# A change to a kernel

A Trainium2 kernel in raw Bass. Each change is traced through the code before it is run; then its result is given, and at the end why.

## The inputs

From the reference program:

~~~python
kernel_name = 'mk_dlrm_tower_d1_rec_r8_c0af91'
~~~

The reference program's inputs, by name, type and shape:

~~~text
dense_ctx: float32 [1024, 16]
ids: int32 [1024, 39]
tbl_0: float32 [1000, 16]
tbl_1: float32 [12500, 16]
tbl_2: float32 [1250, 16]
tbl_3: float32 [12500, 16]
tbl_4: float32 [12500, 16]
tbl_5: float32 [125000, 16]
tbl_6: float32 [1250, 16]
tbl_7: float32 [1000, 16]
tbl_8: float32 [1000, 16]
tbl_9: float32 [1250, 16]
tbl_10: float32 [12500, 16]
tbl_11: float32 [1000, 16]
tbl_12: float32 [125000, 16]
tbl_13: float32 [1000, 16]
tbl_14: float32 [12500, 16]
tbl_15: float32 [1000, 16]
tbl_16: float32 [12500, 16]
tbl_17: float32 [12500, 16]
tbl_18: float32 [12500, 16]
tbl_19: float32 [1000, 16]
tbl_20: float32 [125000, 16]
tbl_21: float32 [1250, 16]
tbl_22: float32 [12500, 16]
tbl_23: float32 [12500, 16]
tbl_24: float32 [125000, 16]
tbl_25: float32 [1250, 16]
tbl_26: float32 [12500, 16]
tbl_27: float32 [12500, 16]
tbl_28: float32 [125000, 16]
tbl_29: float32 [125000, 16]
tbl_30: float32 [12500, 16]
tbl_31: float32 [1000, 16]
tbl_32: float32 [1250, 16]
tbl_33: float32 [1250, 16]
tbl_34: float32 [12500, 16]
tbl_35: float32 [12500, 16]
tbl_36: float32 [12500, 16]
tbl_37: float32 [1250, 16]
tbl_38: float32 [12500, 16]
W_top1: float32 [272, 512]
b_top1: float32 [512]
W_top2: float32 [512, 256]
b_top2: float32 [256]
W_top3: float32 [256, 1]
L0_rec_W1: float32 [128, 39, 39]
L0_rec_b1: float32 [128]
L0_rec_W2: float32 [128, 128, 39]
L0_rec_b2: float32 [128]
~~~

## The kernel

This version passes the check below.

~~~python
from contextlib import ExitStack
import numpy as np
import concourse.bass as bass
from concourse import mybir
F32 = mybir.dt.float32
F32R = mybir.dt.float32r
I32 = mybir.dt.int32
ALU = mybir.AluOpType
ACT = mybir.ActivationFunctionType
AX = mybir.AxisListType
P = 128
B, M, D = 1024, 39, 16
S = 128
NCTX, N1, N2 = 16, 512, 256
DC = 4
CH = DC * P
TILES = B // P
CPT = D // DC
CHUNKS = TILES * CPT
CTS = CHUNKS * DC
KP = 3
EARLY = 32
ROW = D * P
Z_GROUPS = (range(0, 1), range(1, 4), range(4, 7))
NF = 7
NK = M // 2 + 1
F_ROWS = [M * min(KP, NK - KP * t) for t in range(NF)]
MB = 4
NB = -(-M // MB)
BANK_M = [range(MB * k, min(MB * k + MB, M)) for k in range(NB)]
A_BANKS = (0, 2, 4, 6, 8)
V_BANKS = tuple(k for k in range(NB) if k not in A_BANKS)
NA, NV = len(A_BANKS), len(V_BANKS)
V_BEFORE = [sum(len(BANK_M[k]) for k in V_BANKS[:i]) for i in range(NV + 1)]
VM = V_BEFORE[NV]
GB = DC * NB
MAKE_AT = (1, 4, 7, 10, 13, 16, 19)
CONTRACT_AT = (7, 10, 13, 16, 19, 22, 25)
X1_AT = 27
X1L_AT = 31
P1_AT = 34
P1_FOLD_AT = 38
LIFT_AT = (10, 15)
LIFT_COPY_AT = (12, 17)
REP_AT = 26
MERGE_AT = (22, 27, 29)
FOLD_AT = 36
BATCHES = (range(0, 4), range(4, 7))
BATCH_IN = (17, 29)
MLP_AT = (2, 4, 9, 14, 19, 24, 30, 36)
MLP_UNITS = (1, 3, 3, 3, 3, 4, 4, 2)
MLP_STEPS = len(MLP_AT)
RING = 5
P_RING = 3
E_SLOTS = 3
def pair_weights(w1):
    w1 = np.asarray(w1)
    ahead = np.zeros((P, NF, S), w1.dtype)
    back = np.zeros((P, NF, S), w1.dtype)
    for t in range(NF):
        for k in range(KP * t, min(KP * t + KP, NK)):
            for h in range(M):
                p = (k - KP * t) * M + h
                ahead[p, t] = w1[:, h, (h + k) % M]
                if k:
                    back[p, t] = w1[:, (h + k) % M, h]
    return ahead, back
def build(nc, dram, tables, out):
    with ExitStack() as ctx:
        def sb(name, shape, dt=F32):
            return ctx.enter_context(nc.sbuf_tensor(name, shape, dt))
        def ps(name, shape, dt=F32):
            return ctx.enter_context(nc.psum_tensor(name, shape, dt))
        def sem(name):
            return ctx.enter_context(nc.semaphore(name))
        w2h = sb("w2h", [P, M * S], F32R)
        w2l = sb("w2l", [P, M * S], F32R)
        w1 = sb("w1", [P, NF, S])
        wt1 = sb("wt1", [P, 3, N1])
        wt2 = sb("wt2", [P, N1 // P, N2])
        wt3 = sb("wt3", [P, N2 // P])
        bias1 = sb("bias1", [P, 1])
        b2_row = sb("b2_row", [P, S])
        biast1 = sb("biast1", [P, N1 // P])
        biast2 = sb("biast2", [P, N2 // P])
        ident_f = sb("ident_f", [P, P])
        ctx_t = sb("ctx_t", [P, B])
        idx = sb("idx", [P, TILES, M], I32)
        emb = sb("emb", [P, E_SLOTS, M * D])
        e_t = sb("e_t", [P, 5, P])
        z = sb("z", [P, 2, NF + 1, CH])
        x1h = sb("x1h", [P, 2, CH], F32R)
        x1l = sb("x1l", [P, 2, CH], F32R)
        p1acc = sb("p1acc", [P, CH])
        prod = sb("prod", [P, P_RING, NA, CH])
        tree = sb("tree", [P, 2, NA * 2 * S])
        a_sum = sb("a_sum", [P, 2, DC, S])
        acc = sb("acc", [P, 2, 2, DC, S])
        t_sum = sb("t_sum", [P, DC, S])
        p2acc = sb("p2acc", [P, DC, S])
        p1 = sb("p1", [P, B])
        p2 = sb("p2", [P, 4, S])
        p2t = sb("p2t", [P, CH])
        h1 = sb("h1", [P, N1 // P, CH])
        h2 = sb("h2", [P, N2 // P, CH])
        y = sb("y", [1, B])
        w2_f = prod[:, :, :, :].rearrange("p r a n -> p (r a n)")[:, 0:M * S]
        w1_back = tree[:, :, :].rearrange("p r n -> p (r n)")[:, 0:NF * S]
        e_rep = ps("e_rep", [P, CH])
        l1_acc = ps("l1_acc", [P, CH])
        misc = ps("misc", [P, CH])
        bank = ps("bank", [P, RING, CH])
        tail1 = [e_rep[:, 0:P], l1_acc[:, 0:P], misc[:, 0:P], bank[:, 0, 0:P]]
        tail_t, tail3 = bank[:, 1, 0:P], bank[:, 1, 0:P]
        tail2 = [bank[:, 2, 0:P], bank[:, 3, 0:P]]
        back_stage = bank[:, 3:5, :].rearrange("p r n -> p (r n)")[:, 0:NF * S]
        e_rows = [nc.dram_tensor(f"e_rows{r}", ((M + NK - 1) * ROW,), F32) for r in range(2)]
        in_idx0, in_idx, in_ident = sem("in_idx0"), sem("in_idx"), sem("in_ident")
        in_w1, in_w2, in_small = sem("in_w1"), sem("in_w2"), sem("in_small")
        in_emb = [sem(f"in_emb{s}") for s in range(E_SLOTS)]
        out_done = sem("out_done")
        in_late = [sem(f"in_late{s}") for s in range(E_SLOTS)]
        in_rep = [sem(f"in_rep{r}") for r in range(2)]
        et_stored = [sem(f"et_stored{r}") for r in range(2)]
        in_z = [[sem(f"in_z{r}_{k}") for k in range(len(Z_GROUPS))] for r in range(2)]
        back_staged, w1_summed = sem("back_staged"), sem("w1_summed")
        w2h_cast, w2_staged, w2l_made = sem("w2h_cast"), sem("w2_staged"), sem("w2l_made")
        lifted, et_ready, rep_ready = sem("lifted"), sem("et_ready"), sem("rep_ready")
        f_made, f_used = sem("f_made"), sem("f_used")
        x1_relu, x1h_done, x1l_done, l1_free = sem("x1_relu"), sem("x1h_done"), sem("x1l_done"), sem("l1_free")
        p1_done = sem("p1_done")
        bank_ready, a_free, v_step = sem("bank_ready"), sem("a_free"), sem("v_step")
        in_sum = [sem(f"in_sum{r}") for r in range(2)]
        sum3, sum2, sum1, sum0 = sem("sum3"), sem("sum2"), sem("sum1"), sem("sum0")
        sum_first = sem("sum_first")
        merge_step, p2_done = sem("merge_step"), sem("p2_done")
        mlp_mm, mlp_act = sem("mlp_mm"), sem("mlp_act")
        tail_mm, tail_act = sem("tail_mm"), sem("tail_act")
        def wait(eng, s, value):
            if value > 0:
                eng.wait_ge(s, value)
        W2_PIECES = [(CH * k, min(CH * k + CH, M * S)) for k in range(NB)]
        def gathers_before(ct):
            return min((TILES - 1) * M, -(-M * (ct + 9) // 16))
        def wait_early(eng, tile):
            eng.wait_ge(in_emb[tile % E_SLOTS], 16 * EARLY * (tile // E_SLOTS + 1))
        def wait_late(eng, tile):
            eng.wait_ge(in_late[tile % E_SLOTS], 16 * (M - EARLY) * (tile // E_SLOTS + 1))
        def v_steps(ct, i):
            return ct * VM + V_BEFORE[i]
        def wait_bank_free(eng, n):
            ct, k = divmod(n - RING, NB)
            if n < RING:
                return
            if k in A_BANKS:
                eng.wait_ge(a_free, ct * NA + A_BANKS.index(k) + 1)
            else:
                eng.wait_ge(v_step, v_steps(ct, V_BANKS.index(k) + 1))
        block = ctx.enter_context(nc.Block())
        @block.sync
        def _(sp):
            sp.dma_start(idx[:, 0, :], dram["ids"][0:P, :]).then_inc(in_idx0, 16)
            sp.dma_start(ident_f[:, :], dram["ident"]).then_inc(in_ident, 16)
            sp.dma_start(w1_back, dram["w1_back"].rearrange("p t s -> p (t s)")).then_inc(in_w1, 16)
            sp.dma_start(w1[:, :, :], dram["w1_ahead"]).then_inc(in_w1, 16)
            sp.dma_start(idx[:, 1:, :], dram["ids"][P:, :].rearrange("(t p) f -> p t f", p=P)).then_inc(in_idx, 16)
            for g in range(3):
                a, b = 13 * g * S, 13 * (g + 1) * S
                sp.dma_start(w2_f[:, a:b], dram["w2"][:, a:b]).then_inc(in_w2, 16)
            sp.dma_start(bias1[:, :], dram["b1"]).then_inc(in_small, 16)
            sp.dma_start(b2_row[:, :], dram["b2"]).then_inc(in_small, 16)
            sp.dma_start(wt1[:, 0:2, :], dram["W_top1"][0:2 * S, :].rearrange("(k p) n -> p k n", p=P)
                         ).then_inc(in_small, 16)
            sp.dma_start(wt1[0:NCTX, 2, :], dram["W_top1"][2 * S:, :]).then_inc(in_small, 16)
            sp.dma_start(ctx_t[0:NCTX, :], dram["ctx_t"]).then_inc(in_small, 16)
            sp.dma_start(wt2[:, :, :], dram["W_top2"].rearrange("(k p) n -> p k n", p=P)).then_inc(in_small, 16)
            sp.dma_start(wt3[:, :], dram["W_top3"]).then_inc(in_small, 16)
            sp.dma_start(biast1[:, :], dram["b_top1"]).then_inc(in_small, 16)
            sp.dma_start(biast2[:, :], dram["b_top2"]).then_inc(in_small, 16)
            def rows_at(tile, f, ap):
                return bass.AP(tensor=e_rows[tile % 2], offset=f * ROW, ap=ap)
            def store_rows(tile):
                r = tile % 2
                if tile >= 2:
                    for k in range(len(Z_GROUPS)):
                        sp.wait_ge(in_z[1][k], 48 * 2 * (tile - 1))
                    sp.wait_ge(in_rep[1], 48 * 2 * (tile - 1))
                sp.wait_ge(et_ready, 2 * tile + 1)
                sp.dma_start(rows_at(tile, 0, [[P, P], [8 * ROW, 4], [1, P]]), e_t[:, 0:4, :]).then_inc(et_stored[r], 16)
                sp.dma_start(rows_at(tile, M, [[P, P], [8 * ROW, 2], [1, P]]), e_t[:, 0:2, :]).then_inc(et_stored[r], 16)
                sp.dma_start(rows_at(tile, M + 16, [[P, 48], [1, P]]), e_t[0:48, 2, :]).then_inc(et_stored[r], 16)
                sp.wait_ge(et_ready, 2 * tile + 2)
                sp.dma_start(rows_at(tile, 32, [[P, 112], [1, P]]), e_t[0:112, 4, :]).then_inc(et_stored[r], 16)
            def load_shifted(f):
                tile, q = divmod(f, CPT)
                r = f % 2
                sp.wait_ge(et_stored[tile % 2], 64 * (tile // 2 + 1))
                wait(sp, f_used, NF * (f - 1))
                wait(sp, rep_ready, f - 1)
                def piece(h, t, n):
                    return bass.AP(tensor=e_rows[tile % 2], offset=(KP * t + h) * ROW + q * CH,
                                   ap=[[ROW, M], [KP * ROW, n], [1, CH]])
                for h in range(KP):
                    first = bass.AP(tensor=e_rows[tile % 2], offset=q * CH, ap=[[ROW, M], [1, CH]])
                    sp.dma_start(z[h * M:(h + 1) * M, r, NF, :], first).then_inc(in_rep[r], 16)
                for k, ts in enumerate(Z_GROUPS):
                    for h in range(KP):
                        n = sum(KP * t + h < NK for t in ts)
                        sp.dma_start(z[h * M:(h + 1) * M, r, ts[0]:ts[0] + n, :], piece(h, ts[0], n)
                                     ).then_inc(in_z[r][k], 16)
            def store(i):
                a, b = BATCHES[i][0] * P, (BATCHES[i][-1] + 1) * P
                sp.wait_ge(mlp_act, MLP_STEPS * (i + 1))
                sp.dma_start(out[a:b, :].rearrange("n o -> o n"), y[0:1, a:b]).then_inc(out_done, 16)
            for f in range(CHUNKS):
                if f % CPT == 0:
                    store_rows(f // CPT)
                load_shifted(f)
                if f == BATCH_IN[0] + 5:
                    store(0)
            store(1)
            sp.wait_ge(tail_act, 8)
            sp.dma_start(out[B - P:, :].rearrange("n o -> o n"), y[0:1, B - P:]).then_inc(out_done, 16)
            sp.wait_ge(out_done, 16 * 3)
        @block.gpsimd
        def _(pool):
            def gather(n):
                tile, f = divmod(n, M)
                if f == 0 and tile == 0:
                    pool.wait_ge(in_idx0, 16)
                if f == 0 and tile == 1:
                    pool.wait_ge(in_idx, 16)
                if f == 0 and tile >= E_SLOTS:
                    last = (tile - E_SLOTS + 1) * CPT * DC
                    pool.wait_ge(v_step, v_steps(last, 0))
                    pool.wait_ge(a_free, last * NA)
                    pool.wait_ge(lifted, (tile - E_SLOTS + 1) * 2)
                nc.gpsimd.indirect_dma_start(
                    out=emb[:, tile % E_SLOTS, f * D:(f + 1) * D], out_offset=None, in_=tables[f],
                    in_offset=bass.IndirectOffsetOnAxis(ap=idx[:, tile, f:f + 1], axis=0),
                ).then_inc((in_emb if f < EARLY else in_late)[tile % E_SLOTS], 16)
            def products(ct):
                return prod[:, ct % P_RING, :, :].rearrange("p a n -> p (a n)")
            def add_by_transfer(ct):
                pool.wait_ge(a_free, (ct + 1) * NA)
                half = 2 * NA * S
                nc.gpsimd.dma_start(products(ct)[:, 0:half], products(ct)[:, half:2 * half], accum_op=ALU.add
                                    ).then_inc(in_sum[ct % 2], 16)
            def add_first(ct):
                half = 2 * NA * S
                pool.wait_ge(a_free, (ct + 1) * NA)
                nc.gpsimd.tensor_tensor(products(ct)[:, 0:half], products(ct)[:, 0:half], products(ct)[:, half:2 * half],
                                        ALU.add).then_inc(sum_first, 1)
            def add_quarters(ct):
                n = NA * S
                if ct < CTS - 1:
                    pool.wait_ge(in_sum[ct % 2], 16 * (ct // 2 + 1))
                else:
                    pool.wait_ge(sum_first, 1)
                wait(pool, sum0, ct - 1)
                if ct == 0:
                    pool.wait_ge(w1_summed, 1)
                nc.gpsimd.tensor_tensor(tree[:, ct % 2, 0:n], products(ct)[:, 0:n], products(ct)[:, n:2 * n], ALU.add
                                        ).then_inc(sum3, 1)
            def add_inner(ct):
                pool.wait_ge(sum3, ct + 1)
                t = tree[:, ct % 2, :]
                n = NA // 2 * S
                nc.gpsimd.tensor_tensor(t[:, 0:n], t[:, 0:n], t[:, n:2 * n], ALU.add).then_inc(sum2, 1)
            def add_pair(ct):
                pool.wait_ge(sum2, ct + 1)
                t = tree[:, ct % 2, :]
                nc.gpsimd.tensor_tensor(t[:, 0:S], t[:, 0:S], t[:, S:2 * S], ALU.add).then_inc(sum1, 1)
            def add_last(ct):
                pool.wait_ge(sum1, ct + 1)
                c, j = divmod(ct, DC)
                if j == 0:
                    wait(pool, merge_step, 3 * (c - 1))
                t = tree[:, ct % 2, :]
                last = (NA - 1) * S if NA % 2 else 2 * S
                nc.gpsimd.tensor_tensor(a_sum[:, c % 2, j, :], t[:, 0:S], t[:, last:last + S], ALU.add).then_inc(sum0, 1)
            for n in range(M):
                gather(n)
            begun = M
            for ct in range(CTS):
                for n in range(begun, M + gathers_before(ct)):
                    gather(n)
                begun = max(begun, M + gathers_before(ct))
                if ct < CTS - 1:
                    add_by_transfer(ct)
                if ct:
                    add_quarters(ct - 1)
                if ct > 1:
                    add_pair(ct - 2)
                if ct:
                    add_inner(ct - 1)
                if ct > 1:
                    add_last(ct - 2)
            add_pair(CTS - 2)
            add_last(CTS - 2)
            add_first(CTS - 1)
            add_quarters(CTS - 1)
            add_inner(CTS - 1)
            add_pair(CTS - 1)
            add_last(CTS - 1)
        @block.scalar
        def _(act):
            act.wait_ge(in_w1, 32)
            nc.scalar.copy(back_stage, w1_back).then_inc(back_staged, 1)
            for k, (a, b) in enumerate(W2_PIECES):
                act.wait_ge(in_w2, 16 * 3)
                nc.scalar.copy(w2h[:, a:b], w2_f[:, a:b]).then_inc(w2h_cast, 1)
                wait(act, w2l_made, k - 2)
                nc.scalar.copy(bank[:, k % 3, 0:b - a], w2_f[:, a:b]).then_inc(w2_staged, 1)
            act.wait_ge(in_small, 16 * 9)
            def copy_lifted(tile, half):
                act.wait_ge(lifted, 2 * tile + half + 1)
                if tile and not half:
                    act.wait_ge(et_stored[(tile - 1) % 2], 64 * ((tile - 1) // 2 + 1))
                if half:
                    nc.scalar.copy(e_t[0:112, 4, :], misc[0:112, 0:P]).then_inc(et_ready, 1)
                else:
                    nc.scalar.copy(e_t[:, 0:4, :], misc[:, :].rearrange("p (k n) -> p k n", k=4)).then_inc(et_ready, 1)
            def copy_rep(f):
                act.wait_ge(in_rep[f % 2], 48 * (f // 2 + 1))
                wait(act, f_made, NF * f)
                nc.scalar.copy(e_rep[0:KP * M, :], z[0:KP * M, f % 2, NF, :]).then_inc(rep_ready, 1)
            def end_layer1(f):
                act.wait_ge(f_used, NF * (f + 1))
                nc.scalar.activation(l1_acc[:, :], l1_acc[:, :], ACT.Relu, bias=bias1[:, 0:1]).then_inc(x1_relu, 1)
                act.wait_ge(x1_relu, f + 1)
                wait(act, bank_ready, (f - 1) * GB)
                nc.scalar.copy(x1h[:, f % 2, :], l1_acc[:, :]).then_inc(x1h_done, 1)
            def scale_bank(ct, i):
                k, tile, d = A_BANKS[i], ct // (CPT * DC), ct % D
                act.wait_ge(bank_ready, ct * NB + k + 1)
                if i == 0:
                    wait(act, sum3, ct - P_RING + 1)
                    wait_early(act, tile)
                    wait_late(act, tile)
                for n, m in enumerate(BANK_M[k]):
                    last = nc.scalar.activation(prod[:, ct % P_RING, i, n * S:(n + 1) * S],
                                                bank[:, (ct * NB + k) % RING, n * S:(n + 1) * S], ACT.Copy,
                                                scale=emb[:, tile % E_SLOTS, m * D + d:m * D + d + 1])
                last.then_inc(a_free, 1)
            def mlp(i, step):
                tiles = BATCHES[i]
                n = P * len(tiles)
                act.wait_ge(mlp_mm, MLP_STEPS * i + step + 1)
                if step == 0:
                    nc.scalar.copy(p2t[:, 0:n], misc[:, 0:n]).then_inc(mlp_act, 1)
                elif step < 5:
                    nc.scalar.activation(h1[:, step - 1, 0:n], misc[:, 0:n], ACT.Relu, bias=biast1[:, step - 1:step]
                                         ).then_inc(mlp_act, 1)
                elif step < 7:
                    nc.scalar.activation(h2[:, step - 5, 0:n], misc[:, 0:n], ACT.Relu, bias=biast2[:, step - 5:step - 4]
                                         ).then_inc(mlp_act, 1)
                else:
                    a = tiles[0] * P
                    nc.scalar.copy(y[0:1, a:a + n], misc[0:1, 0:n]).then_inc(mlp_act, 1)
            def mlp_tail():
                act.wait_ge(tail_mm, 1)
                nc.scalar.copy(p2t[:, 0:P], tail_t).then_inc(tail_act, 1)
                for o in range(4):
                    act.wait_ge(tail_mm, 2 + o)
                    nc.scalar.activation(h1[:, o, 0:P], tail1[o], ACT.Relu, bias=biast1[:, o:o + 1]
                                         ).then_inc(tail_act, 1)
                for o in range(2):
                    act.wait_ge(tail_mm, 6 + o)
                    nc.scalar.activation(h2[:, o, 0:P], tail2[o], ACT.Relu, bias=biast2[:, o:o + 1]
                                         ).then_inc(tail_act, 1)
                act.wait_ge(tail_mm, 8)
                nc.scalar.copy(y[0:1, B - P:], tail3[0:1, :]).then_inc(tail_act, 1)
            copy_lifted(0, 0)
            copy_lifted(0, 1)
            copy_rep(0)
            for c in range(-1, CHUNKS):
                f = c + 1
                for g in range(GB):
                    if f < CHUNKS and g == X1_AT:
                        end_layer1(f)
                    if c >= 0 and c % CPT == 2 and c // CPT + 1 < TILES and g in LIFT_COPY_AT:
                        copy_lifted(c // CPT + 1, LIFT_COPY_AT.index(g))
                    if f + 1 < CHUNKS and g == REP_AT:
                        copy_rep(f + 1)
                    if c in BATCH_IN:
                        for step in range(MLP_STEPS):
                            if g == MLP_AT[step] + MLP_UNITS[step]:
                                mlp(BATCH_IN.index(c), step)
                    if c >= 0 and g % NB in A_BANKS:
                        scale_bank(c * DC + g // NB, A_BANKS.index(g % NB))
            mlp_tail()
        @block.vector
        def _(dve):
            dve.wait_ge(back_staged, 1)
            nc.vector.tensor_tensor(w1[:, :, :].rearrange("p t s -> p (t s)"),
                                    w1[:, :, :].rearrange("p t s -> p (t s)"), back_stage, ALU.add
                                    ).then_inc(w1_summed, 1)
            for k, (a, b) in enumerate(W2_PIECES):
                dve.wait_ge(w2_staged, k + 1)
                nc.vector.tensor_tensor(w2l[:, a:b], bank[:, k % 3, 0:b - a], w2h[:, a:b].bitcast(F32), ALU.subtract
                                        ).then_inc(w2l_made, 1)
            def make_f(f, t):
                rows = F_ROWS[t]
                dve.wait_ge(rep_ready, f + 1)
                for k, ts in enumerate(Z_GROUPS):
                    if t == ts[0]:
                        dve.wait_ge(in_z[f % 2][k], 48 * (f // 2 + 1))
                nc.vector.tensor_tensor(z[0:rows, f % 2, t, :], e_rep[0:rows, :], z[0:rows, f % 2, t, :], ALU.mult
                                        ).then_inc(f_made, 1)
            def make_x1l(f):
                dve.wait_ge(x1h_done, f + 1)
                nc.vector.tensor_tensor(x1l[:, f % 2, :], l1_acc[:, :], x1h[:, f % 2, :].bitcast(F32), ALU.subtract
                                        ).then_inc(x1l_done, 1)
            def sum_p1(f):
                tile, q = divmod(f, CPT)
                if q == 0:
                    wait(dve, p1_done, tile)
                    nc.vector.tensor_copy(p1acc[:, :], l1_acc[:, :]).then_inc(l1_free, 1)
                    return
                dve.wait_ge(l1_free, f)
                nc.vector.tensor_tensor(p1acc[:, :], p1acc[:, :], l1_acc[:, :], ALU.add).then_inc(l1_free, 1)
            def fold_p1(tile):
                dve.wait_ge(l1_free, CPT * (tile + 1))
                nc.vector.tensor_reduce(p1[:, tile * P:(tile + 1) * P], p1acc[:, :].rearrange("p (d b) -> p b d", d=DC),
                                        AX.X, ALU.add).then_inc(p1_done, 1)
            def scale_add_bank(ct, i):
                k, tile, d = V_BANKS[i], ct // (CPT * DC), ct % D
                c, j = divmod(ct, DC)
                dve.wait_ge(bank_ready, ct * NB + k + 1)
                if i == 0:
                    wait(dve, merge_step, 3 * (c - 1))
                    wait_early(dve, tile)
                    wait_late(dve, tile)
                for n, m in enumerate(BANK_M[k]):
                    step = V_BEFORE[i] + n
                    src = bank[:, (ct * NB + k) % RING, n * S:(n + 1) * S]
                    scale = emb[:, tile % E_SLOTS, m * D + d:m * D + d + 1]
                    dst = acc[:, c % 2, step % 2, j, :]
                    if step >= 2:
                        dve.wait_ge(v_step, ct * VM + step - 1)
                    if step == 1:
                        nc.vector.tensor_scalar(dst, src, scale, None, ALU.mult).then_inc(v_step, 1)
                    else:
                        nc.vector.scalar_tensor_tensor(dst, src, scale, dst if step else b2_row[:, :],
                                                       ALU.mult, ALU.add).then_inc(v_step, 1)
            def merge(c, n, a=0, b=DC, first=0):
                tile, q = divmod(c, CPT)
                step = 3 * c + first
                wait(dve, merge_step, step + n)
                if n == 0:
                    dve.wait_ge(v_step, v_steps(4 * c + b, 0))
                    nc.vector.tensor_tensor(t_sum[:, a:b, :], acc[:, c % 2, 0, a:b, :], acc[:, c % 2, 1, a:b, :], ALU.add
                                            ).then_inc(merge_step, 1)
                if n == 1:
                    dve.wait_ge(sum0, 4 * c + b)
                    nc.vector.tensor_tensor(t_sum[:, a:b, :], t_sum[:, a:b, :], a_sum[:, c % 2, a:b, :], ALU.add
                                            ).then_inc(merge_step, 1)
                if n == 2 and q == 0:
                    wait(dve, p2_done, tile)
                    nc.vector.tensor_scalar(p2acc[:, a:b, :], t_sum[:, a:b, :], 0.0, None, ALU.max
                                            ).then_inc(merge_step, 1)
                if n == 2 and q > 0:
                    nc.vector.scalar_tensor_tensor(p2acc[:, a:b, :], t_sum[:, a:b, :], 0.0, p2acc[:, a:b, :],
                                                   ALU.max, ALU.add).then_inc(merge_step, 1)
            def fold_p2(tile):
                dve.wait_ge(merge_step, 3 * CPT * (tile + 1) + (3 if tile == TILES - 1 else 0))
                if tile == BATCHES[1][0]:
                    dve.wait_ge(mlp_mm, 1)
                if tile == TILES - 1:
                    dve.wait_ge(mlp_mm, MLP_STEPS + 1)
                nc.vector.tensor_reduce(p2[:, tile % 4, :], p2acc[:, :, :].rearrange("p c s -> p s c"), AX.X, ALU.add
                                        ).then_inc(p2_done, 1)
            dve.wait_ge(in_small, 16 * 9)
            for c in range(-1, CHUNKS):
                f = c + 1
                for g in range(GB):
                    if c >= 0 and g % NB in V_BANKS:
                        scale_add_bank(c * DC + g // NB, V_BANKS.index(g % NB))
                    if f < CHUNKS and g in MAKE_AT:
                        make_f(f, MAKE_AT.index(g))
                    if f < CHUNKS and g == X1L_AT:
                        make_x1l(f)
                    if f < CHUNKS and g == P1_AT:
                        sum_p1(f)
                    if f < CHUNKS and f % CPT == CPT - 1 and g == P1_FOLD_AT:
                        fold_p1(f // CPT)
                    if c >= 1 and g in MERGE_AT:
                        merge(c - 1, MERGE_AT.index(g))
                    if c >= CPT and c % CPT == 0 and g == FOLD_AT:
                        fold_p2(c // CPT - 1)
            for n in range(3):
                merge(CHUNKS - 1, n, 0, DC - 1)
            for n in range(3):
                merge(CHUNKS - 1, n, DC - 1, DC, 3)
            fold_p2(TILES - 1)
        @block.tensor
        def _(pe):
            pe.wait_ge(in_ident, 16)
            def lift(tile, half):
                slot = tile % E_SLOTS
                if half:
                    wait_late(pe, tile)
                    pe.wait_ge(et_ready, 2 * tile + 1)
                    nc.tensor.transpose(misc[0:112, 0:P], emb[:, slot, 4 * P:], ident_f[:, :]).then_inc(lifted, 1)
                    return
                wait_early(pe, tile)
                wait(pe, et_ready, 2 * tile)
                wait(pe, mlp_act, MLP_STEPS * sum(c < CPT * tile - 2 for c in BATCH_IN))
                for k in range(4):
                    last = nc.tensor.transpose(misc[:, k * P:(k + 1) * P], emb[:, slot, k * P:(k + 1) * P],
                                               ident_f[:, :])
                last.then_inc(lifted, 1)
            def contract(f, t):
                rows = F_ROWS[t]
                pe.wait_ge(f_made, NF * f + t + 1)
                if t == 0:
                    pe.wait_ge(w1_summed, 1)
                    wait(pe, l1_free, f)
                    wait(pe, x1l_done, f)
                nc.tensor.matmul(l1_acc[:, :], w1[0:rows, t, :], z[0:rows, f % 2, t, :],
                                 start=(t == 0), stop=(t == NF - 1)).then_inc(f_used, 1)
            def layer2_bank(c, j, k):
                ct = c * DC + j
                if j == 0 and k == 0:
                    if c == 0:
                        pe.wait_ge(w2l_made, NB)
                    pe.wait_ge(x1l_done, c + 1)
                n = ct * NB + k
                wait_bank_free(pe, n)
                out_bank = bank[:, n % RING, :]
                a, b = W2_PIECES[k]
                xh, xl = x1h[:, c % 2, j * P:(j + 1) * P], x1l[:, c % 2, j * P:(j + 1) * P]
                ops = [(xh, w2h), (xh, w2l), (xl, w2h)] if k % 2 == 0 else [(xl, w2h), (xh, w2h), (xh, w2l)]
                for n, (x, w) in enumerate(ops):
                    last = nc.tensor.matmul(out_bank[:, 0:b - a], x, w[:, a:b], start=(n == 0), stop=(n == 2))
                last.then_inc(bank_ready, 1)
            def mlp_unit(i, step, unit):
                tiles = BATCHES[i]
                a, n = tiles[0] * P, P * len(tiles)
                if unit == 0:
                    wait(pe, mlp_act, MLP_STEPS * i + step)
                if step == 0:
                    pe.wait_ge(et_ready, 2 * (BATCH_IN[i] // CPT + 1))
                    pe.wait_ge(p2_done, tiles[-1] + 1)
                    pe.wait_ge(in_small, 16 * 9)
                    for k in range(len(tiles)):
                        last = nc.tensor.transpose(misc[:, k * P:(k + 1) * P], p2[:, k, :], ident_f[:, :])
                elif step < 5:
                    o = step - 1
                    w, x = [(wt1[:, 0, :], p1[:, a:a + n]), (wt1[:, 1, :], p2t[:, 0:n]),
                            (wt1[0:NCTX, 2, :], ctx_t[0:NCTX, a:a + n])][unit]
                    if unit == 0:
                        pe.wait_ge(p1_done, tiles[-1] + 1)
                    last = nc.tensor.matmul(misc[:, 0:n], w[:, o * P:(o + 1) * P], x, start=(unit == 0), stop=(unit == 2))
                elif step < 7:
                    o = step - 5
                    last = nc.tensor.matmul(misc[:, 0:n], wt2[:, unit, o * P:(o + 1) * P], h1[:, unit, 0:n],
                                            start=(unit == 0), stop=(unit == 3))
                else:
                    last = nc.tensor.matmul(misc[0:1, 0:n], wt3[:, unit:unit + 1], h2[:, unit, 0:n],
                                            start=(unit == 0), stop=(unit == 1))
                if unit == MLP_UNITS[step] - 1:
                    last.then_inc(mlp_mm, 1)
            def mlp_tail():
                a = B - P
                pe.wait_ge(p1_done, TILES)
                pe.wait_ge(mlp_act, 2 * MLP_STEPS)
                pe.wait_ge(l1_free, CHUNKS)
                pe.wait_ge(f_made, NF * CHUNKS)
                for n in range(CTS * NB, CTS * NB + RING):
                    wait_bank_free(pe, n)
                for o in range(4):
                    nc.tensor.matmul(tail1[o], wt1[0:NCTX, 2, o * P:(o + 1) * P], ctx_t[0:NCTX, a:], start=True, stop=False)
                    nc.tensor.matmul(tail1[o], wt1[:, 0, o * P:(o + 1) * P], p1[:, a:], start=False, stop=False)
                pe.wait_ge(p2_done, TILES)
                nc.tensor.transpose(tail_t, p2[:, 3, :], ident_f[:, :]).then_inc(tail_mm, 1)
                pe.wait_ge(tail_act, 1)
                for o in range(4):
                    nc.tensor.matmul(tail1[o], wt1[:, 1, o * P:(o + 1) * P], p2t[:, 0:P], start=False, stop=True
                                     ).then_inc(tail_mm, 1)
                for k in range(N1 // P):
                    pe.wait_ge(tail_act, 2 + k)
                    for o in range(N2 // P):
                        last = nc.tensor.matmul(tail2[o], wt2[:, k, o * P:(o + 1) * P], h1[:, k, 0:P],
                                                start=(k == 0), stop=(k == 3))
                        if k == 3:
                            last.then_inc(tail_mm, 1)
                for k in range(N2 // P):
                    pe.wait_ge(tail_act, 6 + k)
                    last = nc.tensor.matmul(tail3[0:1, :], wt3[:, k:k + 1], h2[:, k, 0:P], start=(k == 0), stop=(k == 1))
                last.then_inc(tail_mm, 1)
            lift(0, 0)
            lift(0, 1)
            for c in range(-1, CHUNKS):
                f = c + 1
                for g in range(GB):
                    if c >= 0 and c % CPT == 2 and c // CPT + 1 < TILES and g in LIFT_AT:
                        lift(c // CPT + 1, LIFT_AT.index(g))
                    if f < CHUNKS and g in CONTRACT_AT:
                        contract(f, CONTRACT_AT.index(g))
                    if c in BATCH_IN:
                        for step in range(MLP_STEPS):
                            if MLP_AT[step] <= g < MLP_AT[step] + MLP_UNITS[step]:
                                mlp_unit(BATCH_IN.index(c), step, g - MLP_AT[step])
                    if c >= 0:
                        layer2_bank(c, g // NB, g % NB)
            mlp_tail()
def kernel(**inputs):
    from concourse import bacc
    from concourse.bass_utils import run_bass_kernel_spmd
    nc = bacc.Bacc("TRN2", target_bir_lowering=False, num_devices=1)
    arrays = {}
    def load(name, a):
        a = np.ascontiguousarray(a)
        arrays[name] = a
        return nc.dram_tensor(name, a.shape, mybir.dt.from_np(a.dtype), kind="ExternalInput").ap()
    def columns(a):
        return np.asarray(a).reshape(-1, P).T
    ahead, back = pair_weights(inputs["L0_rec_W1"])
    dram = {
        "ids": load("ids", inputs["ids"]),
        "ident": load("ident_const", np.eye(P, dtype=np.float32)),
        "w1_ahead": load("w1_ahead", ahead),
        "w1_back": load("w1_back", back),
        "w2": load("w2_by_h", np.asarray(inputs["L0_rec_W2"]).transpose(1, 2, 0).reshape(S, M * S)),
        "ctx_t": load("ctx_transposed", np.asarray(inputs["dense_ctx"]).T),
        "W_top1": load("w_top1", inputs["W_top1"]),
        "W_top2": load("w_top2", inputs["W_top2"]),
        "W_top3": load("w_top3", columns(inputs["W_top3"])),
        "b1": load("cin_b1", columns(inputs["L0_rec_b1"])),
        "b2": load("cin_b2", np.broadcast_to(np.asarray(inputs["L0_rec_b2"]), (P, S))),
        "b_top1": load("mlp_b1", columns(inputs["b_top1"])),
        "b_top2": load("mlp_b2", columns(inputs["b_top2"])),
    }
    tables = [load(f"tbl_{f}", inputs[f"tbl_{f}"]) for f in range(M)]
    out = nc.dram_tensor("y_out", (B, 1), F32, kind="ExternalOutput").ap()
    build(nc, dram, tables, out)
    result = run_bass_kernel_spmd(nc, [arrays], core_ids=[0])
    return result.results[0]["y_out"]
~~~

## The check

Each version is built for the chip and then run in the instruction-level simulator with its race detector on. The run must end, and the outputs must be finite and agree with the reference within bounds. A version can fail by a data race, a semaphore race, a deadlock, NaN or inf, wrong values, a read of memory that it has not written, or a refusal by the build. The simulator fills memory that was never written with NaN and refuses most reads of bytes that still belong to an earlier tile.

## Change 1, to the kernel above

~~~diff
--- before.py
+++ after.py
@@ -53,6 +53,9 @@
 RING = 5
 P_RING = 3
 E_SLOTS = 3
+SPREAD = 3
+WARM_LATE = 16
+WARM_X1 = 8
 def pair_weights(w1):
     w1 = np.asarray(w1)
     ahead = np.zeros((P, NF, S), w1.dtype)
@@ -65,6 +68,14 @@
                 if k:
                     back[p, t] = w1[:, (h + k) % M, h]
     return ahead, back
+def spread_rows():
+    sel = np.zeros((M, SPREAD + 1, KP * M), np.float32)
+    for s in range(SPREAD + 1):
+        for k in range(KP):
+            for h in range(M):
+                f = h if s == 0 else (h + KP * (s - 1) + k) % M
+                sel[f, s, k * M + h] = 1.0
+    return sel
 def build(nc, dram, tables, out):
     with ExitStack() as ctx:
         def sb(name, shape, dt=F32):
@@ -84,6 +95,7 @@
         biast1 = sb("biast1", [P, N1 // P])
         biast2 = sb("biast2", [P, N2 // P])
         ident_f = sb("ident_f", [P, P])
+        sel = sb("sel", [M, SPREAD + 1, KP * M])
         ctx_t = sb("ctx_t", [P, B])
         idx = sb("idx", [P, TILES, M], I32)
         emb = sb("emb", [P, E_SLOTS, M * D])
@@ -105,6 +117,7 @@
         h2 = sb("h2", [P, N2 // P, CH])
         y = sb("y", [1, B])
         w2_f = prod[:, :, :, :].rearrange("p r a n -> p (r a n)")[:, 0:M * S]
+        rep_copy = prod[0:KP * M, 0, 0, :]
         w1_back = tree[:, :, :].rearrange("p r n -> p (r n)")[:, 0:NF * S]
         e_rep = ps("e_rep", [P, CH])
         l1_acc = ps("l1_acc", [P, CH])
@@ -125,6 +138,8 @@
         in_z = [[sem(f"in_z{r}_{k}") for k in range(len(Z_GROUPS))] for r in range(2)]
         back_staged, w1_summed = sem("back_staged"), sem("w1_summed")
         w2h_cast, w2_staged, w2l_made = sem("w2h_cast"), sem("w2_staged"), sem("w2l_made")
+        in_sel, d0_turned, d0_ready, spread = sem("in_sel"), sem("d0_turned"), sem("d0_ready"), sem("spread")
+        rep_copied = sem("rep_copied")
         lifted, et_ready, rep_ready = sem("lifted"), sem("et_ready"), sem("rep_ready")
         f_made, f_used = sem("f_made"), sem("f_used")
         x1_relu, x1h_done, x1l_done, l1_free = sem("x1_relu"), sem("x1h_done"), sem("x1l_done"), sem("l1_free")
@@ -167,6 +182,7 @@
             for g in range(3):
                 a, b = 13 * g * S, 13 * (g + 1) * S
                 sp.dma_start(w2_f[:, a:b], dram["w2"][:, a:b]).then_inc(in_w2, 16)
+            sp.dma_start(sel[:, :, :], dram["sel"]).then_inc(in_sel, 16)
             sp.dma_start(bias1[:, :], dram["b1"]).then_inc(in_small, 16)
             sp.dma_start(b2_row[:, :], dram["b2"]).then_inc(in_small, 16)
             sp.dma_start(wt1[:, 0:2, :], dram["W_top1"][0:2 * S, :].rearrange("(k p) n -> p k n", p=P)
@@ -200,11 +216,12 @@
                 def piece(h, t, n):
                     return bass.AP(tensor=e_rows[tile % 2], offset=(KP * t + h) * ROW + q * CH,
                                    ap=[[ROW, M], [KP * ROW, n], [1, CH]])
-                for h in range(KP):
+                for h in range(KP if f else 0):
                     first = bass.AP(tensor=e_rows[tile % 2], offset=q * CH, ap=[[ROW, M], [1, CH]])
                     sp.dma_start(z[h * M:(h + 1) * M, r, NF, :], first).then_inc(in_rep[r], 16)
                 for k, ts in enumerate(Z_GROUPS):
-                    for h in range(KP):
+                    ts = [t for t in ts if f or t >= SPREAD]
+                    for h in range(KP if ts else 0):
                         n = sum(KP * t + h < NK for t in ts)
                         sp.dma_start(z[h * M:(h + 1) * M, r, ts[0]:ts[0] + n, :], piece(h, ts[0], n)
                                      ).then_inc(in_z[r][k], 16)
@@ -322,7 +339,7 @@
                 else:
                     nc.scalar.copy(e_t[:, 0:4, :], misc[:, :].rearrange("p (k n) -> p k n", k=4)).then_inc(et_ready, 1)
             def copy_rep(f):
-                act.wait_ge(in_rep[f % 2], 48 * (f // 2 + 1))
+                act.wait_ge(in_rep[f % 2], 48 * (f // 2 + f % 2))
                 wait(act, f_made, NF * f)
                 nc.scalar.copy(e_rep[0:KP * M, :], z[0:KP * M, f % 2, NF, :]).then_inc(rep_ready, 1)
             def end_layer1(f):
@@ -373,7 +390,11 @@
                 nc.scalar.copy(y[0:1, B - P:], tail3[0:1, :]).then_inc(tail_act, 1)
             copy_lifted(0, 0)
             copy_lifted(0, 1)
-            copy_rep(0)
+            act.wait_ge(d0_turned, 1)
+            nc.scalar.copy(z[0:M, 0, NF, :], bank[0:M, SPREAD, :]).then_inc(d0_ready, 1)
+            act.wait_ge(rep_ready, 1)
+            act.wait_ge(w2l_made, NB)
+            nc.scalar.copy(rep_copy, e_rep[0:KP * M, :]).then_inc(rep_copied, 1)
             for c in range(-1, CHUNKS):
                 f = c + 1
                 for g in range(GB):
@@ -403,9 +424,16 @@
             def make_f(f, t):
                 rows = F_ROWS[t]
                 dve.wait_ge(rep_ready, f + 1)
+                if f == 0 and t < SPREAD:
+                    dve.wait_ge(rep_copied, 1)
+                    dve.wait_ge(spread, t + 1)
+                    nc.vector.tensor_tensor(z[0:rows, 0, t, :], rep_copy[0:rows, :], bank[0:rows, t, :], ALU.mult
+                                            ).then_inc(f_made, 1)
+                    return
                 for k, ts in enumerate(Z_GROUPS):
-                    if t == ts[0]:
-                        dve.wait_ge(in_z[f % 2][k], 48 * (f // 2 + 1))
+                    if t == ts[0] or (f == 0 and t == SPREAD and t in ts):
+                        loads = f // 2 + (0 if f % 2 == 0 and k == 0 else 1)
+                        dve.wait_ge(in_z[f % 2][k], 48 * loads)
                 nc.vector.tensor_tensor(z[0:rows, f % 2, t, :], e_rep[0:rows, :], z[0:rows, f % 2, t, :], ALU.mult
                                         ).then_inc(f_made, 1)
             def make_x1l(f):
@@ -590,8 +618,27 @@
                     pe.wait_ge(tail_act, 6 + k)
                     last = nc.tensor.matmul(tail3[0:1, :], wt3[:, k:k + 1], h2[:, k, 0:P], start=(k == 0), stop=(k == 1))
                 last.then_inc(tail_mm, 1)
+            def warm(n):
+                for _ in range(n):
+                    nc.tensor.matmul(bank[:, 4, :], w2h[:, 0:P], w2h[:, 0:CH], start=True, stop=True)
+            def spread_first():
+                for d in range(DC):
+                    turned = emb[:, 0, :].rearrange("p (f d) -> p d f", d=D)[:, d, :]
+                    last = nc.tensor.transpose(bank[0:M, SPREAD, d * P:(d + 1) * P], turned, ident_f[:, :])
+                last.then_inc(d0_turned, 1)
+                pe.wait_ge(in_sel, 16)
+                pe.wait_ge(d0_ready, 1)
+                nc.tensor.matmul(e_rep[0:KP * M, :], sel[:, 0, :], z[0:M, 0, NF, :], start=True, stop=True
+                                 ).then_inc(rep_ready, 1)
+                for t in range(SPREAD):
+                    nc.tensor.matmul(bank[0:KP * M, t, :], sel[:, t + 1, :], z[0:M, 0, NF, :], start=True, stop=True
+                                     ).then_inc(spread, 1)
+            pe.wait_ge(w2l_made, NB)
+            pe.wait_ge(w1_summed, 1)
             lift(0, 0)
+            warm(WARM_LATE)
             lift(0, 1)
+            spread_first()
             for c in range(-1, CHUNKS):
                 f = c + 1
                 for g in range(GB):
@@ -599,6 +646,8 @@
                         lift(c // CPT + 1, LIFT_AT.index(g))
                     if f < CHUNKS and g in CONTRACT_AT:
                         contract(f, CONTRACT_AT.index(g))
+                        if f == 0 and g == CONTRACT_AT[-1]:
+                            warm(WARM_X1)
                     if c in BATCH_IN:
                         for step in range(MLP_STEPS):
                             if MLP_AT[step] <= g < MLP_AT[step] + MLP_UNITS[step]:
@@ -621,6 +670,7 @@
     dram = {
         "ids": load("ids", inputs["ids"]),
         "ident": load("ident_const", np.eye(P, dtype=np.float32)),
+        "sel": load("spread_const", spread_rows()),
         "w1_ahead": load("w1_ahead", ahead),
         "w1_back": load("w1_back", back),
         "w2": load("w2_by_h", np.asarray(inputs["L0_rec_W2"]).transpose(1, 2, 0).reshape(S, M * S)),
~~~

### Trace

1. Hunks in order.
 - Constants `SPREAD`, `WARM_LATE`, `WARM_X1`, and `spread_rows()`, a 0/1 array of (39, 4, 117).
 - SBUF `sel` [39, 4, 117] and the alias `rep_copy = prod[0:KP * M, 0, 0, :]`.
 - Semaphores `in_sel`, `d0_turned`, `d0_ready`, `spread`, `rep_copied`.
 - SP: one load into `sel`; for f=0 the `NF` slot and z slots 0..2 are no longer loaded.
 - ACT: new count in `copy_rep`; `copy_rep(0)` becomes a copy from `bank` slot 3 into z and a copy from `e_rep` into `rep_copy`.
 - DVE: `make_f(0, t<3)` reads `rep_copy` and `bank[t]`; new `in_z` counts.
 - PE: `warm` into `bank[4]`, `spread_first`, two waits before `lift(0, 0)`, and a warm burst after `contract(0, 6)`.
 - Host: the `sel` input.

2. Space: is there room? `sel` adds 4·117·4 = 1872 bytes per partition. The old buffers total 195140 (the largest are z 32768, prod 30720, w2h and w2l 19968 each), so the new total is 197012. About 208 KiB (212992) is usable, so it fits by some 15 KiB. PSUM gains no tensor.

3. Does the replacement data match the old? `turned` is `emb[:, 0, :]` viewed "p (f d) -> p d f" at d, [128, 39] with step 16. The transpose puts it at `bank[0:39, 3, d*128:(d+1)*128]`, so row f, column d·128+b holds emb[b, f, d]. The old path stored `e_rows` at f·ROW + d·P + b and read CH = 512 columns from q=0: d = 0..3 in the same layout. Selector s=0 repeats row h in each of 3 groups, as the three `first` loads did. Selector s=t+1 picks (h+3t+k)%39, the row that `piece(k, t, ·)` reads, the wrap being stored from row M on. Each column of `sel` has a single 1.0, so products are copies. Values agree.

4. Shapes and operand rules. The matmul `sel[:, 0, :]` [39,117] by `z[0:M, 0, NF, :]` [39,512] gives [117,512] fp32, one bank of 2 KiB. All operands start at partition 0. `make_f` for t<3 multiplies SBUF `rep_copy` by PSUM `bank[t]`. A VectorE instruction may take only one tensor input from PSUM, as the Trainium skill's PSUM page says; the copy to SBUF meets that. F_ROWS[0..2] = 117 rows, all written by the matmul. `warm` uses F32R for both operands, [128,128] and [128,512], into 512 fp32 columns. Legal.

5. Who still owns `bank` when PE begins? Setup uses slots 0..2 for `bank[:, k % 3, ...]` and 3..4 for `back_stage`. PE now runs `pe.wait_ge(w2l_made, NB)`, after DVE's tenth subtract has read its staging, and `pe.wait_ge(w1_summed, 1)`, after DVE has read slots 3 and 4. Both come before `warm`, which reads w2h; DVE's tenth subtract followed ACT's tenth `w2_staged`, and all w2h casts precede that on ACT's strict FIFO. No setup access remains open.

6. PSUM collisions inside the prologue. PE transposes into slot 3, then `pe.wait_ge(d0_ready, 1)` covers ACT's read of slot 3. PE writes `e_rep`; ACT reads it after `act.wait_ge(rep_ready, 1)` while PE writes slots 0..2: different banks. DVE reads slot t after `spread >= t+1`, while PE may be writing slot t+1. DVE reads `e_rep` only from t=3, after its own `rep_copied` wait, so ACT's read of that bank is over. Disjoint at each moment.

7. Could layer 2 or the second warm burst overwrite a slot being read? `warm(WARM_X1)` touches slot 4, which nobody reads now. `layer2_bank(0,0,0)` returns early from `wait_bank_free` for n<5, but first runs `pe.wait_ge(x1l_done, 1)`. That chain is x1l, x1h_done, f_used 7, f_made 7, so DVE's reads of slots 0..2 are complete. Slot 4's rewrites are all on PE, whose matmuls start and complete in program order according to the Trainium skill's TensorE page.

8. `rep_copy` lies over `w2_f` and over prod slot 0. Reads of `w2_f` are ACT's own w2h casts and staging copies; `act.wait_ge(w2l_made, NB)` follows them all. The next write is `scale_bank(0, 0)`, which waits for `bank_ready` 1, behind x1l_done 1 and so behind f_made 3. Ordered on both sides.

9. z slot 0. DVE writes z[.., 0, 0..2] first, with no DMA into it for f=0. `load_shifted(2)` rewrites that half after `wait(sp, f_used, 7)`; f_used 7 follows all the spread matmuls that read slot `NF`, since PE issues them earlier. DMAs of f=0 fill only t=3 and t=4..6, and DVE reads just those.

10. Counts. `in_z[0][0]` gets nothing at f=0 and 48 at f=2; the wait at f=2 is 48·(1+0)=48; at f=30 it is 48·15, and fifteen loads (f=2..30 even) were issued. `in_z[0][1]` gets 48 at f=0 from ts=[3], n=1 in three DMAs; the wait is at t=3 through the new clause, loads=1. f=2 wants 96, given. `in_z[0][2]`: ts=[4,5,6], n=3,3,2, still 48. Odd f: f//2+1, as before. `in_rep[0]`: `copy_rep(2)` wants 48, the first load there; f=30 wants 720 = 15·48. `in_rep[1]`: f=1 wants 48·(0+1). `store_rows` waits on index 1 alone, whose loads are untouched. Can a later load meet an earlier wait? f=2's transfers need f_used 7, past DVE's wait; f=4's need f_used 21 and rep_ready 3. No.

11. `rep_ready` now has two incrementers, PE then ACT. ACT's first increment, `copy_rep(1)`, comes after its own `act.wait_ge(rep_ready, 1)` and f_made 7. So value 1 is always PE's, and the order is forced. `copy_rep(1)` overwrites `e_rep` only after DVE's f=0 reads.

12. Deadlock? PE waits for setup by ACT and DVE, which never wait on PE there. Then lifted 1, et_ready 1, lifted 2, et_ready 2, d0_turned, d0_ready, rep_ready, rep_copied and spread run in a chain with no way back: ACT's waits stand in that same order. `in_sel` is a plain load, and `in_small` still has nine. The chain ends.

13. emb slot 0 is read by the new transposes after lifted 2 could be reached. Tile 3's gathers also wait `pool.wait_ge(a_free, last * NA)` with last=16, which depends on bank results issued later by PE. Closed; `wait_early` and `wait_late` on PE cover the first read.

14. Weighing: no fault was found. The riskiest new access is DVE's read of `bank[t]` and `rep_copy` against their later overwriting, closed by `pe.wait_ge(x1l_done, c + 1)`. The forecast is that the version passes, with slight doubt left over builder checks on the strided transpose operand.

Verdict before the run: it passes the check (chance of passing: 90 in 100).

### Result

The version passed the check.

## Why change 1 passed

A near version failed with a semaphore race:

~~~text
SemaphoreRace: PE (I-13612) waits for semaphore $106 in_emb0 >= 416, which can be met by Pool (I-624) (incremented it to 16), Pool (I-627) (incremented it to 32), Pool (I-630) (incremented it to 48), Pool (I-633) (incremented it to 64), Pool (I-636) (incremented it to 80), Pool (I-639) (incremented it to 96), Pool (I-642) (incremented it to 112), Pool (I-645) (incremented it to 128), Pool (I-648) (incremented it to 144), Pool (I-651) (incremented it to 160), Pool (I-654) (incremented it to 176), Pool (I-657) (incremented it to 192), Pool (I-660) (incremented it to 208), Pool (I-663) (incremented it to 224), Pool (I-666) (incremented it to 240), Pool (I-669) (incremented it to 256), Pool (I-6 [cut]
~~~

From that version to this one:

~~~diff
--- before.py
+++ after.py
@@ -55,6 +55,5 @@
 E_SLOTS = 3
 SPREAD = 3
-WARM_FROM = 26
-WARM_EACH = 3
+WARM_LATE = 16
 WARM_X1 = 8
 def pair_weights(w1):
@@ -637,11 +636,6 @@
             pe.wait_ge(w2l_made, NB)
             pe.wait_ge(w1_summed, 1)
-            for n in range(WARM_FROM, EARLY):
-                pe.wait_ge(in_emb[0], 16 * n)
-                warm(WARM_EACH)
             lift(0, 0)
-            for n in range(M - EARLY):
-                wait(pe, in_late[0], 16 * n)
-                warm(WARM_EACH)
+            warm(WARM_LATE)
             lift(0, 1)
             spread_first()
~~~

The place most easily broken is the start of PE's queue. Tile 0's gathers, 39 indirect DMAs from Pool, put 32 increments of 16 on `in_emb[0]` and 7 on `in_late[0]`, and PE warms up around the two lifts while they land.

The near version waited there on parts of the count: `pe.wait_ge(in_emb[0], 16 * n)` from `WARM_FROM = 26`. Its message names `in_emb0 >= 416`, and 16·26 = 416. It lists gathers I-624, I-627 and so on as able to meet that wait: with all 32 in flight, any 26 may finish first. The loop on `in_late[0]` had the same form, but the visible part of the message does not reach it.

This version keeps only full counts. `wait_early` asks for 16·32 = 512 and `wait_late` for 16·7 = 112, so every gather of the group must have landed; tile 3's gathers into that slot wait for `a_free` 80 first. `warm(WARM_LATE)` adds no wait of its own on a gather and reads only `w2h`, which `pe.wait_ge(w2l_made, NB)` covers.

The rule is in the message, and the Trainium skill's DMA page says likewise that an intermediate value does not tell which bytes have landed. The partial waits gated only `warm`, so wrong data from them on a chip is unlikely; not run.

The trace in hindsight. The forecast was right. Steps 5, 7 and 10 decided it: the handover of `bank`, layer 2 held behind `x1l_done`, and the new `in_z` and `in_rep` counts. Recounted: 195140 + 1872 = 197012 bytes; 48·15 = 720 with fifteen loads; f_used 21 for f=4; `a_free` 16·5 = 80. Step 13 names `wait_early` and `wait_late` but does not say that they ask for the whole count, which is what the near version's fault turns on. The result settles step 14's doubt about builder checks on the strided transpose operand. No step rested on left-out lines.

To carry over. When warm-up or pacing work is added beside several DMAs that share one semaphore, check that every wait counts each DMA whose increment is ordered neither after the wait nor after the increments that the wait counts, even where the gated work reads none of their data.
